# A change to a kernel

A Trainium2 kernel in raw Bass. Each change is traced through the code before it is run; then its result is given, and at the end why.

## The inputs

From the reference program:

~~~python
kernel_name = 'mk_adaln_d2_jaxref_r8_f9ac0c'
~~~

The reference program's inputs, by name, type and shape:

~~~text
L0_attn_J: float32 [4, 1024, 128]
L0_attn_W_Q: float32 [128, 128]
L0_attn_W_K: float32 [128, 128]
L0_attn_gamma: float32 [128]
L0_attn_beta: float32 [128]
L0_ffn_gate_w: float32 [8, 128]
L0_ffn_gate_b: float32 [8]
L0_ffn_w1: float32 [8, 128, 512]
L0_ffn_b1: float32 [8, 512]
L0_ffn_w2: float32 [8, 512, 128]
L0_ffn_b2: float32 [8, 128]
L0_c: float32 [4, 128]
L0_wmod: float32 [128, 768]
L1_attn_W_emb: float32 [2048, 128]
L1_attn_W_anchor: float32 [64, 64]
L1_attn_W_out: float32 [128, 1024]
L1_attn_b_out: float32 [128]
L1_ffn_w1_w: float32 [512, 128]
L1_ffn_w1_s: float32 [512]
L1_ffn_w2_w: float32 [512, 128]
L1_ffn_w2_s: float32 [512]
L1_ffn_h1_w: float32 [512, 512]
L1_ffn_h1_s: float32 [512]
L1_ffn_h2_w: float32 [512, 512]
L1_ffn_h2_s: float32 [512]
L1_ffn_w3_w: float32 [128, 512]
L1_ffn_w3_s: float32 [128]
L1_c: float32 [4, 128]
L1_wmod: float32 [128, 768]
~~~

## The kernel

This version passes the check below. Parts that the changes do not touch are left out, as marked.

~~~python
import itertools
from contextlib import ExitStack
import concourse.bass as bass
from concourse import mybir
ALU = mybir.AluOpType
ACT = mybir.ActivationFunctionType
F32 = mybir.dt.float32
F32R = mybir.dt.float32r
I32 = mybir.dt.int32
U32 = mybir.dt.uint32
X = mybir.AxisListType.X
B, N, D = 4, 1024, 128
T = N // 128
G, GT = 2, 4
GW = GT * 128
E, HC = 8, 4
# ... lines 17 to 22 left out
NT = (B * N * TOP_K + E * (GW - 1)) // GW
DUMMY = E * REGION
NCOL = 9
C1A0, SA0, C1B0, SB0, GA1, GABO, C1B1, SB1, GBS3 = range(NCOL)
NROW = 5
R_GG, R_GBETA, R_GB0, R_C1A1, R_SA1 = range(NROW)
# ... lines 29 to 33 left out
    def __init__(self, sem, jobs, by=1):
        self.sem, self.jobs, self.by = sem, list(jobs), by
        self.at = {job: i for i, job in enumerate(self.jobs)}
# ... lines 37 to 43 left out
    def raise_(self, job):
        assert self.jobs[self.raised % len(self.jobs)] == job, (job, self.jobs[self.raised % len(self.jobs)])
        self.raised += 1
        return self.sem, self.by
class Once:
    def __init__(self, sem, jobs):
        self.sem, self.jobs = sem, list(jobs)
        self.at = {job: i for i, job in enumerate(self.jobs)}
        self.raised = 0
    def done(self, job):
        return self.sem, self.at[job] + 1
    def raise_(self, job):
        assert self.jobs[self.raised] == job, (job, self.jobs[self.raised])
        self.raised += 1
        return self.sem, 1
def build(nc, ins, out):
    ctx = ExitStack()
    with ctx:
        def sb(name, shape, dt=F32):
            return ctx.enter_context(nc.sbuf_tensor(name, shape, dt))
        def sem(name):
            return ctx.enter_context(nc.semaphore(name))
        def f(ap):
            return ap.bitcast(F32)
        xa = sb("xa", [128, B, T, 128])
# ... lines 69 to 74 left out
        onehot = sb("onehot", [32, 1024], F32R)
        rows = sb("rows", [128, B, NROW, 128])
        modt = sb("modt", [128, B, NCOL])
        ident = sb("ident", [128, 128])
        wwt = sb("wwt", [128, 128])
        ltri = sb("ltri", [128, 128], F32R)
        ones_r = sb("ones_r", [128, 128], F32R)
# ... lines 82 to 86 left out
        fs = sb("fs", [128, 4 * HC + 1])
        neghalf = sb("neghalf", [128, T])
        jv = sb("jv", [128, 32])
# ... lines 90 to 102 left out
        pad = sb("pad", [128, 1])
# ... lines 104 to 107 left out
        bout = sb("bout", [128, 1])
        stats = sb("stats", [128, T, 6])
        LNS = ("L0a", "L0i", "L0b", "L1a", "L1b")
        mv = {k: sb(f"mv_{k}", [128, T, 2]) for k in LNS}
        ve = {k: sb(f"ve_{k}", [128, T]) for k in LNS}
        rs = {k: sb(f"rs_{k}", [128, B, T]) for k in LNS}
        nmr = {k: sb(f"nmr_{k}", [128, B, T]) for k in ("L0a", "L0b")}
        silu = sb("silu", [128, 8])
        gs = sb("gs", [128, 128])
        pmean = sb("pmean", [128, 1])
# ... lines 118 to 138 left out
        def at(name, kb, shape, dt=F32):
            return nc.alloc_sbuf_tensor_at(name, shape, dt, offset=arena_at + kb * 1024)
# ... lines 141 to 146 left out
        raw = [at(f"raw{i}", 24 * i, [128, 2, 2, 512]) for i in range(2)]
# ... lines 148 to 152 left out
        oh_f = at("oh_f", 48, [32, 1024])
# ... lines 154 to 159 left out
        pm = at("pm", 76, [128, 2, 128])
        pcat = at("pcat", 77, [128, 2, 128])
        zb = at("zb", 80, [128, 2, T, 128])
        h1T = at("h1T", 88, [128, 2, G, GW])
        h1 = at("h1", 96, [128, 2, T, 128])
        wm = at("wm", 80, [128, 2, 768])
        mod = at("mod", 88, [128, 2, 6, 128])
        all_rows = at("all_rows", 96, [128, NROW, 128])
# ... lines 168 to 173 stand in the diff
        yT = at("yT", 90, [128, 2, GW])
        ended = at("ended", 72, [128, NT, E])
        ended_at = at("ended_at", 79, [128, NT, E])
        mpick = at("mpick", 73, [128, NT, HC, E])
# ... lines 178 to 188 left out
        ps = ctx.enter_context(nc.psum_tensor("ps", [128, 8, 512], F32))
        scratch = nc.dram_tensor("rows_by_batch", (B, NROW * 128), F32, kind="Internal").ap()
# ... lines 191 to 193 left out
        gs2, ts, cs, bs, tiles_ = range(G), range(T), range(HC), range(B), range(NT)
        bgs = [(b, g) for b in bs for g in gs2]
        l_mod, l_mod1, l_ln, l_small, l_rows, l_rows1, l_scr, l_ffn, l_emb, l_dummy, l_pad = (sem(n) for n in
            ("mod_loaded", "mod1_loaded", "gamma_beta_loaded", "small_loaded", "rows_loaded", "rows1_loaded", "rows_written",
             "ffn_loaded", "emb_loaded", "dummy_written", "pads_written"))
        l_x = [sem(f"x_loaded{b}") for b in bs]
        l_w = [sem(f"w_loaded{q}") for q in range(4)]
# ... lines 201 to 208 stand in the diff
        pe_zT, pe_h0 = Once(sem("pe_zT"), bgs), Once(sem("pe_h0"), bgs)
        pe_gram, pe_P = Once(sem("pe_gram"), bs), Once(sem("pe_P"), bs)
# ... lines 211 to 223 stand in the diff
        dve_gt, dve_gap, dve_sel, dve_w = (Once(sem(n), bs) for n in ("dve_gt", "dve_gap", "dve_sel", "dve_w"))
        dve_rank, dve_pos = Once(sem("dve_rank"), bs), Once(sem("dve_pos"), bs)
        dve_tot, dve_meta, dve_ypos = Once(sem("dve_tot"), bs), sem("dve_meta"), sem("dve_ypos")
# ... lines 227 to 230 left out
        mp_x, mp_f, mp_s, mp_y = (Once(sem(n), o) for n, o in
                                  (("mp_x", tiles_), ("mp_f", jcs), ("mp_s", tiles_), ("mp_y", tiles_)))
        ma_hi, ma_gelu, ma_y = (Once(sem(n), o) for n, o in (("ma_hi", tiles_), ("ma_gelu", jcs), ("ma_y", tiles_)))
        md_lo, md_split, md_y = (Once(sem(n), o) for n, o in (("md_lo", tiles_), ("md_split", jcs), ("md_y", tiles_)))
# ... lines 235 to 240 left out
        pe_logits = Events(sem("pe_logits"), ts)
        pe_maxT = Events(sem("pe_maxT"), ts)
        pe_shift = Events(sem("pe_shift"), ts)
        pe_z = Events(sem("pe_z"), ts)
        pe_attnT = Events(sem("pe_attnT"), [(t, h) for t in ts for h in range(2)])
# ... lines 246 to 255 left out
        act_maxT = Events(sem("act_maxT"), ts)
        act_exp = Events(sem("act_exp"), ts)
        act_attnT = Events(sem("act_attnT"), [(t, h) for t in ts for h in range(2)])
# ... lines 259 to 274 left out
        dve_max = Events(sem("dve_max"), ts)
        dve_rec = Events(sem("dve_rec"), ts)
# ... lines 277 to 286 left out
        every = [v for i, v in enumerate(every) if v not in every[:i] and v not in ln_events] + ln_events
# ... lines 288 to 290 left out
                    (1, "h2"): (pe_ffn, (1, "h1", 3))}
        ffn_outs = [j for o in ffn_order for j in ffn_jobs(*o)]
# ... lines 293 to 298 stand in the diff
        L1_PARTS = [(fab, 0, 1024), (fh1, 1024, 2048), (fh2, 3072, 2048), (fy, 5120, 512)]
        def hset(s):
            return hid[:, s] if s < 2 else hidc[:, 0]
        def col(j, b):
            return modt[:, b, j:j + 1]
        def over_tiles(row, b, n):
            return rows[:, b, row, :].unsqueeze(1).broadcast_to([128, n, 128])
# ... lines 306 to 309 left out
        def _(sp):
            def load(dst, src, s):
                sp.dma_start(dst, src).then_inc(s, 16)
            for ev in every:
                sp.sem_inc(ev.sem, ev.credit())
# ... lines 315 to 320 left out
            for dst, src in [(wkq[:, 0, :], ins["W_K"]), (wkq[:, 1, :], ins["W_Q"]), (gatew[:, :], ins["gate_w"]),
                             (bout[:, :], ins["b_out"]), (fs[:, :], ins["scales"]), (b1[:, :], ins["b1"]),
                             (b2[:, :], ins["b2"]), (gateb[:, :], ins["gate_b"].partition_broadcast(128))]:
                load(dst, src, l_small)
            for b in range(1, B):
                load(xa[:, b], by_tile(ins["x"][b]), l_x[b])
            def expert_weights(q):
# ... lines 328 to 339 stand in the diff
            for q in range(4):
                sp.wait_ge(w_lo[q], 2)
                load(wsplit[2 * q:2 * q + 2].rearrange("e p n -> p e n"),
# ... lines 343 to 345 left out
            sp.wait_ge(w_stored[2], 16)
            load(ffn_raw[:, :], ins["ffn"], l_ffn)
            sp.wait_ge(dve_meta, 1)
            sp.nop(nofuse=True)
            row = sp.alloc_register("row")
# ... lines 351 to 354 left out
            def weights(j):
                sp.reg_load(which, expert[0:1, j:j + 1])
                load(f(wbuf[:, j % 3]).rearrange("p w s n -> p (w s n)"),
                     wsplit[bass.ds(sp.snap(which), 1)].rearrange("o p n -> p (o n)"), m_w[j % 3])
# ... lines 359 to 361 left out
            def store_y(j):
                sp.wait_ge(*md_y.done(j))
                load(ydisp[j * GW:(j + 1) * GW, :].rearrange("(p i) d -> p i d", i=GT), ysb[:, j % 2], y_stored[j % 2])
            for q in range(4):
                sp.wait_ge(w_stored[q], 16)
            sp.wait_ge(dve_ypos, 1)
            for j in range(3):
                weights(j)
            sp.wait_ge(l_dummy, 16)
            sp.wait_ge(l_pad, E * 16)
            for b in bs:
                sp.wait_ge(scattered[b], TOP_K * T * 16)
# ... lines 374 to 388 left out
            for b in bs:
                for g in gs2:
                    sp.wait_ge(*dve_res.now(("F", g), b))
                    load(by_tile(out[b])[:, g * GT:(g + 1) * GT, :], xb[:, b % 2, g * GT:(g + 1) * GT, :],
                         out_stored[b % 2][g])
            for i in range(2):
                for g in gs2:
                    sp.wait_ge(out_stored[i][g], 16 * B // 2)
        @block.gpsimd
        def _(pool):
            gp = nc.gpsimd
            gp.memset(ident[:, :], 0.0).then_inc(u_pool, 1)
            gp.memset(ones[:, :], 1.0).then_inc(u_pool, 1)
            gp.memset(ones_f[:, :], 1.0).then_inc(u_pool, 1)
            gp.memset(neghalf[:, :], -0.5).then_inc(u_pool, 1)
            gp.memset(oh_f[:, :], 0.0).then_inc(u_pool, 1)
# ... lines 405 to 414 left out
            gp.memset(zeros[:, :, :], 0.0).then_inc(u_pool, 1)
            def rstd(k, b):
                pool.wait_ge(*dve_var[k].done(b))
                gp.tensor_tensor(rs[k][:, b, :], ve[k][:, :], neghalf[:, :], ALU.pow)\
                    .then_inc(*pool_rs[k].raise_(b))
            def scatter(b, part):
                pool.wait_ge(*act_h1.done((b, 1)))
                pool.wait_ge(*dve_pos.done(b))
                for t in part:
# ... lines 424 to 436 stand in the diff
                    if b and (t, k) == (g * GT, 0):
                        pool.wait_ge(*dve_comb.now(g, b - 1))
                    gp.indirect_dma_start(yb[:, k, t, :], None, ydisp,
# ... lines 440 to 445 left out
            def modulate(g, b):
                pool.wait_ge(*norm["L1a"].now(g, b))
                h = hn[:, g * GT:(g + 1) * GT, :]
                gp.tensor_tensor(h, h, over_tiles(R_C1A1, b, GT), ALU.mult).then_inc(*pool_mul.raise_(g))
                pool.wait_ge(*pool_mul.now(g, b))
                gp.tensor_tensor(h, h, over_tiles(R_SA1, b, GT), ALU.add).then_inc(*pool_h.raise_(g))
# ... lines 452 to 459 left out
            for b in bs:
                more = b + 1 < B
# ... lines 462 to 469 left out
                for t in range(1, T):
# ... lines 471 to 475 left out
                    gp.tensor_tensor(asum, asum, ring[:, 2 * (t % 2):2 * (t % 2) + 2, :]
                                     .rearrange("p a n -> p (a n)"), ALU.add).then_inc(*pool_asum.raise_(t))
# ... lines 478 to 486 left out
                if more:
                    pool.wait_ge(*dve_split.now((1, "ab", HC - 1), b))
# ... lines 489 to 491 left out
        def _(act):
            sc = nc.scalar
            def copy(dst, src, scale=1.0):
                return sc.activation(dst, src, ACT.Copy, scale=scale)
# ... lines 496 to 499 left out
            def from_psum(bank, dst, ev, job, func=ACT.Copy, **kw):
                sc.activation(dst, ps[:, bank, :], func, **kw).then_inc(*ev.raise_(job))
            def expert_hi(q):
                act.wait_ge(l_w[q], 32)
                if q >= 2:
                    act.wait_ge(w_stored[q - 2], 16)
                copy(parts[q % 2][:, :, :, :, :].rearrange("p e w s n -> p w e s n")[:, :, :, 0, :], raw[q % 2][:, :, :, :])\
# ... lines 507 to 513 stand in the diff
                        last.then_inc(*ev.raise_((b, t // GT)))
            def z_made(b):
                if b >= 2:
                    act.wait_ge(*pe_zT.done((b - 2, 1)))
                normalize("L0a", xa[:, b], z[:, b % 2], b, act_z)
# ... lines 519 to 522 left out
            def h0T_out(b, g):
                act.wait_ge(*pe_zT.done((b, g)))
                if b >= 2:
                    act.wait_ge(*pe_jn.done((b - 2, 1)))
                from_psum(z_bank(b, g), h0T[:, b % 2, g, :], act_h0T, (b, g), ACT.Identity, scale=col(C1A0, b), bias=col(SA0, b))
            def h0_out(b, g):
                act.wait_ge(*pe_h0.done((b, g)))
                if b:
                    act.wait_ge(*pe_gram.done(b - 1))
                from_psum(z_bank(b, g), h0[:, g * GT:(g + 1) * GT, :].rearrange("p t d -> p (t d)"), act_h0, (b, g))
            def gram_out(b):
                act.wait_ge(*pe_gram.done(b))
                if b:
                    act.wait_ge(*pe_P.done(b - 1))
                copy(gs[:, :], ps[:, 1, 0:128]).then_inc(*act_gs.raise_(b))
            def h1T_out(b, g):
                act.wait_ge(*pe_zbT.done((b, g)))
                if b >= 2:
                    act.wait_ge(*pe_gate.done(b - 2))
                    act.wait_ge(*pe_h1.done((b - 2, 1)))
                from_psum(7, h1T[:, b % 2, g, :], act_h1T, (b, g), ACT.Identity, scale=col(C1B0, b), bias=col(SB0, b))
            def h1_out(b, g):
                act.wait_ge(*pe_h1.done((b, g)))
                if b >= 2:
                    act.wait_ge(scattered[b - 2], TOP_K * T * 16)
                from_psum(7, h1[:, b % 2, g * GT:(g + 1) * GT, :].rearrange("p t d -> p (t d)"), act_h1, (b, g))
            def tanh(b):
                act.wait_ge(*dve_gap.done(b))
# ... lines 551 to 556 stand in the diff
            load_table(ACT.Tanh)
            def first_half(b):
                for g in gs2:
# ... lines 560 to 593 stand in the diff
            def x_hi(j):
                act.wait_ge(*mp_x.done(j))
                if j >= 2:
                    act.wait_ge(*mp_f.done((j - 2, HC - 1)))
# ... lines 598 to 643 left out
            def hidden(g, part, b, midway=None):
                dst = hset(sets[g, part])
# ... lines 646 to 699 left out
            for b in bs:
                more = b + 1 < B
# ... lines 702 to 757 left out
        def _(dve):
            v = nc.vector
            flat = "p a n -> p (a n)"
            first, second = [sem("dve_chain_a"), 0], [sem("dve_chain_b"), 0]
            chains = {"setup": first, "rows": first, "experts": first, **{b: second for b in bs}}
            def settle(own, ins_):
                chain = chains[own]
                chain[1] += 1
                ins_.then_inc(chain[0], 1)
                dve.wait_ge(chain[0], chain[1])
# ... lines 768 to 779 left out
            def split(own, dst_hi, dst_lo, src, ev, job):
                settle(own, v.tensor_copy(dst_hi, src))
                v.tensor_tensor(dst_lo, src, f(dst_hi), ALU.subtract).then_inc(*ev.raise_(job))
# ... lines 783 to 786 left out
            def over_j(ap, n=E):
                return ap.unsqueeze(1).broadcast_to([128, NT, n])
            def inverse_root(k, b):
                own, y, v_ = "rows", rs[k][:, b, :], ve[k][:, :]
                dve.wait_ge(*dve_var[k].done(b))
                settle(own, v.tensor_scalar(y.bitcast(I32), v_.bitcast(I32), -0.5, ROOT_BITS, ALU.mult, ALU.add))
                for _ in range(3):
# ... lines 794 to 802 stand in the diff
            def minus_mean(k, b):
                if b < POOL_ROOTS[k]:
                    dve.wait_ge(*pool_rs[k].done(b))
                v.scalar_tensor_tensor(nmr[k][:, b, :], mv[k][:, :, 0], -1.0, rs[k][:, b, :], ALU.mult, ALU.mult)\
                    .then_inc(*dve_nmr[k].raise_(b))
            def centred(b):
                own = "rows"
                dve.wait_ge(*pe_P.done(b))
                if b >= 2:
                    dve.wait_ge(*pe_jn.done((b - 2, 1)))
                v.scalar_tensor_tensor(pm[:, b % 2, :], ps[:, 1, 128:256], D ** -0.5, ident[:, :], ALU.mult, ALU.add)\
                    .then_inc(*dve_pm.raise_(b))
# ... lines 815 to 823 stand in the diff
            def inner_stats(b):
                for g in gs2:
# ... lines 826 to 832 stand in the diff
                        last = v.scalar_tensor_tensor(xa[:, b, t, :], jn(t, 4), rs["L0i"][:, b, t:t + 1], xa[:, b, t, :],
                                                      ALU.mult, ALU.add)
                    last.then_inc(*dve_x1.raise_((b, g)))
                dve.wait_ge(*dve_x1.done((b, 1)))
            def second_stats(b):
                v.memset(pad[:, :], 0.0)
                norm_stats("rows", "L0b", 0, [xa[:, b, t, :] for t in ts]).then_inc(*dve_var["L0b"].raise_(b))
            def choose(b):
                own = "rows"
                dve.wait_ge(*pe_gate.done(b))
                v.tensor_tensor(gt[:, :, :], ps[:, 6, GATES].rearrange("p (t e) -> p t e", t=T), over_t(gateb[:, :]),
                                ALU.add).then_inc(*dve_gt.raise_(b))
                dve.wait_ge(*dve_gt.done(b))
                settle(own, v.tensor_reduce(best[:, 0, :], gt[:, :, :], X, ALU.max))
                for k, src in enumerate((gt, g2)):
# ... lines 848 to 851 left out
                    if k == 0:
# ... lines 853 to 856 left out
                        v.tensor_tensor(gap[:, :], best[:, 0, :], best[:, 2, :], ALU.subtract).then_inc(*dve_gap.raise_(b))
                v.tensor_tensor(sel[:, :, :], chosen[:, b, 0], chosen[:, b, 1], ALU.add).then_inc(*dve_sel.raise_(b))
                dve.wait_ge(*dve_sel.done(b))
            def totals(b):
                settle("rows", v.tensor_reduce(tsum[:, :], f(sel[:, :, :]).rearrange("p t e -> p e t"), X, ALU.add))
                dve.wait_ge(*pe_rank.done(b))
                v.tensor_tensor(tot[:, :], f(tot[:, :]), tsum[:, :], ALU.add).then_inc(*dve_tot.raise_(b))
            def weights(b):
                dve.wait_ge(*act_th.done(b))
                v.tensor_scalar(wgt[:, b, 0, :], th[:, :], 0.5, 0.5, ALU.mult, ALU.add)
                v.tensor_scalar(wgt[:, b, 1, :], th[:, :], -0.5, 0.5, ALU.mult, ALU.add).then_inc(*dve_w.raise_(b))
            def positions(b):
                own = "rows"
                dve.wait_ge(*pe_rank.done(b))
                v.tensor_tensor(rank[:, :, :], ps[:, 6, RANKS].rearrange("p (t e) -> p t e", t=T), over_t(erow[:, :]),
                                ALU.add).then_inc(*dve_rank.raise_(b))
                dve.wait_ge(*dve_rank.done(b))
                settle(own, v.tensor_tensor(place[:, :, :, :], chosen[:, b],
                                            rank[:, :, :].unsqueeze(1).broadcast_to([128, TOP_K, T, E]), ALU.mult))
                settle(own, v.tensor_reduce(posf[:, b], place[:, :, :, :], X, ALU.add))
                v.tensor_copy(pos[:, b], posf[:, b]).then_inc(*dve_pos.raise_(b))
            def plan_tiles():
# ... lines 879 to 909 left out
                v.tensor_reduce(b2sel[:, :], ended_at[:, :, :], X, ALU.add).then_inc(dve_meta, 1)
            def y_positions():
# ... lines 912 to 917 left out
                settle(own, v.tensor_reduce(movedf[:, :], moved[:, :, :], X, ALU.add))
                settle(own, v.tensor_tensor(movedf[:, :], movedf[:, :], posf[:, :, :, :].rearrange("p b k t -> p (b k t)"),
                                            ALU.add))
                v.tensor_copy(ypos[:, :, :, :].rearrange("p b k t -> p (b k t)"), movedf[:, :]).then_inc(dve_ypos, 1)
            def remainders(q, i):
                dve.wait_ge(*w_hi.done(q))
# ... lines 924 to 969 stand in the diff
            v.tensor_scalar(tot[:, :], jv[:, 0:E], 0.0, None, ALU.mult)
# ... lines 971 to 1014 stand in the diff
                w, at_, n = L1_PARTS[i]
                dve.wait_ge(*f_hi.done(i))
                v.tensor_tensor(w[:, 1, :], ffn_raw[:, at_:at_ + n], f(w[:, 0, :]), ALU.subtract).then_inc(f_lo, 1)
# ... lines 1018 to 1021 left out
            def split_expert(j, c):
# ... lines 1023 to 1026 left out
                if c in ACT_HI:
                    v.tensor_tensor(lo, ring[:, c, :], f(hi), ALU.subtract).then_inc(*md_split.raise_((j, c)))
# ... lines 1029 to 1062 left out
            def normalized(k, g, b):
                dve.wait_ge(*root[k].now(g, b))
                for i in range(GT):
                    t = g * GT + i
                    dst = hn[:, t, :] if k == "L1a" else misc[:, g, i * 128:(i + 1) * 128]
# ... lines 1068 to 1112 left out
            def hidden(g, part, b, midway=None):
                if (g, part) in set_free:
                    ev, job = set_free[g, part]
                    dve.wait_ge(*ev.now(job, b))
                dst = hset(sets[g, part])
# ... lines 1118 to 1154 left out
            settle("rows", v.tensor_reduce(flag[:, :], ps[0:1, 0, 0:128], X, ALU.max))
            settle("rows", v.tensor_scalar(flag[:, :], flag[:, :], 0.0, None, ALU.is_gt))
# ... lines 1157 to 1165 left out
            for b in bs:
                more = b + 1 < B
# ... lines 1168 to 1225 left out
        def _(pe):
            te = nc.tensor
# ... lines 1228 to 1231 left out
            def three(out_, w, x, first, last_, all_=True):
                te.matmul(out_, w(0), x(0), start=first, stop=False)
                if not all_:
                    return te.matmul(out_, w(0), x(1), start=False, stop=last_)
                te.matmul(out_, w(0), x(1), start=False, stop=False)
                return te.matmul(out_, w(1), x(0), start=False, stop=last_)
            def tiles(x, g):
                return [x[:, t, :] for t in range(g * GT, (g + 1) * GT)]
# ... lines 1240 to 1246 stand in the diff
                    pe.wait_ge(*act_h0.done((b - 1, g if b < 2 else 1)))
                transposes(z_bank(b, g), tiles(z[:, b % 2], g)).then_inc(*pe_zT.raise_((b, g)))
            def h0_back(b, g):
                pe.wait_ge(*act_h0T.done((b, g if b < 2 else 1)))
                if g and b >= 2:
                    pe.wait_ge(*act_h0.done((b, 0)))
                transposes(z_bank(b, g), quarters(h0T[:, b % 2, g, :])).then_inc(*pe_h0.raise_((b, g)))
            def gram(b):
                if b:
                    pe.wait_ge(*dve_pm.done(b - 1))
                for g in gs2:
                    pe.wait_ge(*act_h0.done((b, g)))
                    for t in range(g * GT, (g + 1) * GT):
                        last = te.matmul(ps[:, 1, 0:128], h0[:, t, :], h0[:, t, :], start=t == 0, stop=t == T - 1)
                last.then_inc(*pe_gram.raise_(b))
            def product(b):
                pe.wait_ge(*act_gs.done(b))
                te.matmul(ps[:, 1, 128:256], wwt[:, :], gs[:, :], start=True, stop=True).then_inc(*pe_P.raise_(b))
            def first_half(b):
                for g in gs2:
                    z_transposed(b, g)
                for g in gs2:
                    h0_back(b, g)
                gram(b)
                product(b)
# ... lines 1272 to 1276 left out
            def jn_raw(b):
                pe.wait_ge(*dve_pm.done(b))
                if b:
                    pe.wait_ge(*dve_var["L0i"].done(b - 1))
                for g in gs2:
                    rows_times(b, 2, pm[:, b % 2, :], g, pe_raw)
            def jn_centred(b):
                pe.wait_ge(*dve_pcat.done(b))
                for g in gs2:
                    if b:
# ... lines 1287 to 1293 stand in the diff
                    pe.wait_ge(*act_h0.done((1, 1)))
                transposes(7, tiles(zb[:, b % 2], g)).then_inc(*pe_zbT.raise_((b, g)))
# ... lines 1296 to 1307 left out
            def ranks(b):
# ... lines 1309 to 1311 left out
                r_ = ps[:, 6, RANKS]
                last = te.matmul(r_, ltri[:, :], sel[:, :, :].rearrange("p t e -> p (t e)"), start=True, stop=False)
                for t in range(T - 1):
                    n = T - 1 - t
                    last = te.matmul(r_[:, (t + 1) * E:], ones_r[:, :],
                                     sel[:, t, :].unsqueeze(1).broadcast_to([128, n, E]),
                                     start=False, stop=False, skip_group_check=True)
                last = te.matmul(r_, ones_r[:, :], tot[:, :].unsqueeze(1).broadcast_to([128, T, E]),
# ... lines 1320 to 1364 stand in the diff
            pe.wait_ge(*dve_tot.done(B - 1))
            pe.wait_ge(*dve_rank.done(B - 1))
            te.matmul(ps[:, 6, COUNTS], ones_r[:, :], tot[:, :], start=True, stop=True).then_inc(pe_cnt, 1)
# ... lines 1368 to 1472 left out
            def first_layer(g, b, all_):
                pe.wait_ge(*dve_hT.now(("ffn", g), b))
                for c in cs:
                    for k in "ab":
                        pe.wait_ge(*bank_read((g, k, c), b))
                        at_ = ("ab".index(k) * HC + c) * 128
                        three(ps[:, ffn_bank(g, k, c), :], lambda i: fab[:, i, at_:at_ + 128], lambda i: hT[:, i, g, :],
                              True, True, all_).then_inc(*pe_ffn.raise_((g, k, c)))
            def hidden_layer(g, part, w, src, b, all_, midway=None):
                x = hset(sets[g, src])
                for pair in range(2):
                    if pair and midway:
                        midway()
                    for kc in cs:
                        pe.wait_ge(*dve_split.now((g, src, kc), b))
                        for o in (2 * pair, 2 * pair + 1):
                            if kc == 0:
                                pe.wait_ge(*bank_read((g, part, o), b))
                            at_ = kc * 512 + o * 128
# ... lines 1492 to 1544 left out
            def second_layer(all_):
# ... lines 1546 to 1551 left out
                for b in bs:
                    more = b + 1 < B
# ... lines 1554 to 1636 left out
~~~

## The check

Each version is built for the chip and then run in the instruction-level simulator with its race detector on. The run must end, and the outputs must be finite and agree with the reference within bounds. A version can fail by a data race, a semaphore race, a deadlock, NaN or inf, wrong values, a read of memory that it has not written, or a refusal by the build. The simulator fills memory that was never written with NaN and refuses most reads of bytes that still belong to an earlier tile.

## Change 1, to the kernel above

~~~diff
--- before.py
+++ after.py
@@ -168,6 +168,7 @@
         work = at("work", 99, [128, 4, 128])
         gb_rows = at("gb_rows", 101, [128, 2, 128])
         wkq = at("wkq", 102, [128, 2, 128])
+        first_rows = at("first_rows", 103, [128, 2, 128])
         wbuf = at("wbuf", 56, [128, 3, 2, 2, 512], F32R)
         xs = at("xs", 80, [128, 3, GT, 128])
         ysb = at("ysb", 86, [128, 2, GT, 128])
@@ -201,8 +202,9 @@
         w_stored = [sem(f"w_stored{q}") for q in range(4)]
         scattered = [sem(f"scattered{b}") for b in bs]
         u_pool, u_silu = sem("consts_made"), sem("silu_made")
-        pe_setup = Once(sem("pe_setup"), ["raw0", "raw1", "ww", "cols", "iota"])
-        dve_setup = Once(sem("dve_setup"), ["mod", "rows", "modt", "wwt", "consts", "jv"])
+        pe_setup = Once(sem("pe_setup"), ["cols0", "raw0", "raw1", "ww", "rows", "cols"])
+        dve_setup = Once(sem("dve_setup"), ["modt0", "wwt", "consts", "rows", "modt", "jv"])
+        act_raw, pool_rows, pool_mod = Once(sem("act_raw"), range(2)), Once(sem("pool_rows"), range(2)), sem("pool_mod")
         w_hi, w_lo = Once(sem("w_hi"), range(4)), [sem(f"w_lo{q}") for q in range(4)]
         f_hi, f_lo = Once(sem("f_hi"), range(4)), sem("f_lo")
         u_emb, u_anch, u_anch_hi, u_vout = (sem(n) for n in ("emb_made", "anch_made", "anch_hi", "vout_made"))
@@ -211,13 +213,14 @@
         pe_raw, pe_jn = Once(sem("pe_raw"), bgs), Once(sem("pe_jn"), bgs)
         pe_zbT, pe_h1 = Once(sem("pe_zbT"), bgs), Once(sem("pe_h1"), bgs)
         pe_gate, pe_rank, pe_cnt = Once(sem("pe_gate"), bs), Once(sem("pe_rank"), bs), sem("pe_cnt")
-        act_z, act_zb = Once(sem("act_z"), bgs), Once(sem("act_zb"), bgs)
+        act_z, act_zb = Once(sem("act_z"), bgs[1:]), Once(sem("act_zb"), bgs[1:])
+        dve_z = Once(sem("dve_z"), ["z", "zb"])
         act_h0T, act_h0 = Once(sem("act_h0T"), bgs), Once(sem("act_h0"), bgs)
         act_h1T, act_h1 = Once(sem("act_h1T"), bgs), Once(sem("act_h1"), bgs)
         act_gs, act_th = Once(sem("act_gs"), bs), Once(sem("act_th"), bs)
         dve_var = {k: Once(sem(f"dve_var_{k}"), bs) for k in ("L0a", "L0i", "L0b")}
         dve_nmr = {k: Once(sem(f"dve_nmr_{k}"), bs) for k in ("L0a", "L0b")}
-        POOL_ROOTS = {"L0a": B, "L0i": B, "L0b": 1}
+        POOL_ROOTS = {"L0a": 3, "L0i": 2, "L0b": 1}
         pool_rs = {k: Once(sem(f"pool_rs_{k}"), range(n)) for k, n in POOL_ROOTS.items()}
         dve_pm, dve_pcat = Once(sem("dve_pm"), bs), Once(sem("dve_pcat"), bs)
         dve_x1 = Once(sem("dve_x1"), bgs)
@@ -293,6 +296,10 @@
         FFN_BANKS = 6
         def ffn_bank(*job):
             return 2 + (ffn_outs.index(job) + 1) % FFN_BANKS
+        def z_done(b, g):
+            return act_z.done((b, g)) if b or g else dve_z.done("z")
+        def zb_done(b, g):
+            return act_zb.done((b, g)) if b or g else dve_z.done("zb")
         def z_bank(b, g):
             return 7 if g and b < 2 else 0
         GATES, RANKS, COUNTS = slice(0, T * E), slice(T * E, 2 * T * E), slice(2 * T * E, 2 * T * E + E)
@@ -328,12 +335,13 @@
                 for i, w in enumerate(("w1", "w2")):
                     load(raw[q % 2][:, i].rearrange("p e n -> p (e n)"), ins[w][:, q * 1024:(q + 1) * 1024], l_w[q])
             expert_weights(0)
-            sp.wait_ge(*dve_setup.done("rows"))
-            load(scratch.rearrange("b (r d) -> b r d", r=NROW), all_rows[0:B], l_scr)
-            sp.wait_ge(l_scr, 16)
-            for first, s in ((True, l_rows), (False, l_rows1)):
-                r = slice(0, R_GB0) if first else slice(R_GB0, NROW)
-                load(rows[:, :, r, :], scratch.rearrange("b (r d) -> b r d", r=NROW)[:, r, :].partition_broadcast(128), s)
+            for i, s in enumerate((l_rows, l_rows1)):
+                r = (slice(0, R_GB0), slice(R_GB0, NROW))[i]
+                there = scratch.rearrange("b (r d) -> b r d", r=NROW)[:, r, :]
+                sp.wait_ge(*pool_rows.done(i))
+                load(there, all_rows[0:B, r], l_scr)
+                sp.wait_ge(l_scr, 16 * (i + 1))
+                load(rows[:, :, r, :], there.partition_broadcast(128), s)
             expert_weights(1)
             sp.wait_ge(u_pool, 10)
             load(disp[DUMMY:DUMMY + GW, :].rearrange("(p i) d -> p i d", i=GT), zeros[:, :, :], l_dummy)
@@ -424,13 +432,37 @@
                     for k in range(TOP_K):
                         gp.indirect_dma_start(disp, bass.IndirectOffsetOnAxis(pos[:, b, k, t:t + 1].bitcast(U32), 0),
                                               h1[:, b % 2, t, :], None).then_inc(scattered[b], 16)
-            for k, b in (("L0a", 0), ("L0a", 1), ("L0a", 2), ("L0i", 0), ("L0a", 3), ("L0b", 0), ("L0i", 1)):
+            done = [0]
+            def settled(ins_):
+                done[0] += 1
+                ins_.then_inc(pool_mod, 1)
+                pool.wait_ge(pool_mod, done[0])
+            def modulation(l):
+                pool.wait_ge(*act_raw.done(l))
+                mj = mod[0:B, l].rearrange("p (a j) d -> p j a d", a=2)
+                w_ = work[0:B]
+                settled(gp.tensor_scalar(mj[:, 1], mj[:, 1], 1.0, None, ALU.add))
+                settled(gp.tensor_scalar(w_[:, 0:2, :], mj[:, 2], 0.0, 2.0, ALU.is_ge, ALU.mult))
+                settled(gp.tensor_scalar(w_[:, 0:2, :], w_[:, 0:2, :], -1.0, None, ALU.add))
+                settled(gp.tensor_tensor(w_[:, 2:4, :], w_[:, 0:2, :], mj[:, 2], ALU.mult))
+                settled(gp.tensor_scalar(w_[:, 2:4, :], w_[:, 2:4, :], 0.25, None, ALU.max))
+                settled(gp.tensor_tensor(mj[:, 2], w_[:, 0:2, :], w_[:, 2:4, :], ALU.mult))
+            r_ = all_rows[0:B]
+            rstd("L0a", 0)
+            modulation(0)
+            pool.wait_ge(l_ln, 32)
+            settled(gp.tensor_tensor(r_[:, R_GG, :], mod[0:B, 0, 2, :], gb_rows[0:B, 0, :], ALU.mult))
+            gp.tensor_tensor(r_[:, R_GBETA, :], mod[0:B, 0, 2, :], gb_rows[0:B, 1, :], ALU.mult)\
+                .then_inc(*pool_rows.raise_(0))
+            rstd("L0a", 1)
+            modulation(1)
+            settled(gp.tensor_copy(r_[:, R_GB0, :], mod[0:B, 0, 5, :]))
+            settled(gp.tensor_copy(r_[:, R_C1A1, :], mod[0:B, 1, 1, :]))
+            gp.tensor_copy(r_[:, R_SA1, :], mod[0:B, 1, 0, :]).then_inc(*pool_rows.raise_(1))
+            for k, b in (("L0i", 0), ("L0b", 0), ("L0i", 1), ("L0a", 2)):
                 rstd(k, b)
             for b in bs:
-                scatter(b, range(0, 4))
-                if b + 2 < B:
-                    rstd("L0i", b + 2)
-                scatter(b, range(4, T))
+                scatter(b, ts)
             def gather(b, places):
                 for t, k in places:
                     g = t // GT
@@ -507,7 +539,7 @@
                     .then_inc(*w_hi.raise_(q))
             def normalize(k, src, dst, b, ev):
                 act.wait_ge(*dve_nmr[k].done(b))
-                for t in ts:
+                for t in ts if b else range(GT, T):
                     last = sc.activation(dst[:, t, :], src[:, t, :], ACT.Identity, scale=rs[k][:, b, t:t + 1],
                                          bias=nmr[k][:, b, t:t + 1])
                     if t % GT == GT - 1:
@@ -551,6 +583,11 @@
                 if b:
                     act.wait_ge(*dve_w.done(b - 1))
                 sc.activation(th[:, :], gap[:, :], ACT.Tanh, scale=0.5).then_inc(*act_th.raise_(b))
+            def raw_out(l):
+                act.wait_ge(*pe_setup.done(f"raw{l}"))
+                for j in range(2):
+                    last = copy(mod[0:B, l, 3 * j:3 * j + 3, :].rearrange("p j d -> p (j d)"), ps[0:B, 2 + 2 * l + j, 0:384])
+                last.then_inc(*act_raw.raise_(l))
             act.wait_ge(l_mod, 32)
             sc.activation(silu[:, :], silu[:, :], ACT.Silu).then_inc(u_silu, 1)
             act.wait_ge(u_pool, 5)
@@ -560,34 +597,28 @@
                     h0T_out(b, g)
                 for g in gs2:
                     h0_out(b, g)
+                gram_out(b)
+            raw_out(0)
             z_made(0)
+            raw_out(1)
+            act.wait_ge(*dve_setup.done("modt0"))
+            first_half(0)
+            z_made(1)
+            first_half(1)
             act.wait_ge(*dve_setup.done("modt"))
-            first_half(0)
-            gram_out(0)
-            z_made(1)
-            z_made(2)
-            first_half(1)
-            gram_out(1)
             for b in bs:
-                more = b + 2 < B
                 zb_made(b)
                 for g in gs2:
                     h1T_out(b, g)
-                    if more:
-                        h0T_out(b + 2, g)
-                if b + 1 < B:
-                    expert_hi((0, 1, 3)[b])
+                if b + 2 < B:
+                    z_made(b + 2)
                 for g in gs2:
                     h1_out(b, g)
-                    if more:
-                        h0_out(b + 2, g)
-                if more:
-                    gram_out(b + 2)
-                if b == 0:
-                    z_made(3)
                 tanh(b)
-                if b == 1:
-                    expert_hi(2)
+                if b + 2 < B:
+                    first_half(b + 2)
+                for q in ((0,), (1,), (2, 3), ())[b]:
+                    expert_hi(q)
             act.wait_ge(l_ffn, 16)
             for i, (w, at_, n) in enumerate(L1_PARTS):
                 copy(w[:, 0, :], ffn_raw[:, at_:at_ + n]).then_inc(*f_hi.raise_(i))
@@ -794,9 +825,23 @@
                     settle(own, v.tensor_tensor(newton[:, 0, :], y, v_, ALU.mult))
                     settle(own, v.scalar_tensor_tensor(newton[:, 1, :], newton[:, 0, :], -0.5, y, ALU.mult, ALU.mult))
                     settle(own, v.scalar_tensor_tensor(y, newton[:, 1, :], 1.5, y, ALU.add, ALU.mult))
+            def norm_ready(k, b):
+                if b >= POOL_ROOTS[k]:
+                    inverse_root(k, b)
+                minus_mean(k, b)
+            def half_normalized(k, dst, job):
+                for t in range(GT):
+                    last = v.tensor_scalar(dst[:, 0, t, :], xa[:, 0, t, :], rs[k][:, 0, t:t + 1], nmr[k][:, 0, t:t + 1],
+                                           ALU.mult, ALU.add)
+                last.then_inc(*dve_z.raise_(job))
             def beta(b):
                 dve.wait_ge(*act_z.done((b, 1)))
-                settle("rows", v.tensor_tensor(xa[:, b], xa[:, b], over_tiles(R_GBETA, b, T), ALU.add))
+                if b == 0:
+                    dve.wait_ge(*dve_z.done("z"))
+                row = over_tiles(R_GBETA, b, T) if b else first_rows[:, 1, :].unsqueeze(1).broadcast_to([128, T, 128])
+                if b == 1:
+                    dve.wait_ge(l_rows, 16)
+                settle("rows", v.tensor_tensor(xa[:, b], xa[:, b], row, ALU.add))
             def first_stats(b):
                 dve.wait_ge(l_x[b], 16)
                 norm_stats("rows", "L0a", 0, [xa[:, b, t, :] for t in ts]).then_inc(*dve_var["L0a"].raise_(b))
@@ -815,9 +860,8 @@
                 dve.wait_ge(*dve_pm.done(b))
                 settle(own, v.tensor_reduce(pmean[:, :], pm[:, b % 2, :], X, ALU.add))
                 settle(own, v.tensor_scalar(pmean[:, :], pmean[:, :], -1.0 / D, None, ALU.mult))
-                if b == 0:
-                    dve.wait_ge(l_rows, 16)
-                v.scalar_tensor_tensor(pcat[:, b % 2, :], pm[:, b % 2, :], pmean[:, :], rows[:, b, R_GG, :], ALU.add, ALU.mult)\
+                v.scalar_tensor_tensor(pcat[:, b % 2, :], pm[:, b % 2, :], pmean[:, :],
+                                       rows[:, b, R_GG, :] if b else first_rows[:, 0, :], ALU.add, ALU.mult)\
                     .then_inc(*dve_pcat.raise_(b))
             def jn(t, bank):
                 return ps[:, bank + t // GT, (t % GT) * 128:(t % GT + 1) * 128]
@@ -826,7 +870,8 @@
                     dve.wait_ge(*pe_raw.done((b, g)))
                 norm_stats("rows", "L0i", 0, [jn(t, 2) for t in ts]).then_inc(*dve_var["L0i"].raise_(b))
             def residual_1(b):
-                dve.wait_ge(*pool_rs["L0i"].done(b))
+                if b < POOL_ROOTS["L0i"]:
+                    dve.wait_ge(*pool_rs["L0i"].done(b))
                 for g in gs2:
                     dve.wait_ge(*pe_jn.done((b, g)))
                     for t in range(g * GT, (g + 1) * GT):
@@ -924,46 +969,36 @@
                 v.tensor_tensor(parts[q % 2][:, :, i, 1, :], raw[q % 2][:, i], f(parts[q % 2][:, :, i, 0, :]),
                                 ALU.subtract).then_inc(w_lo[q], 1)
             first_stats(0)
-            minus_mean("L0a", 0)
-            def modulation(l):
-                m = mod[0:B, l]
-                for j in range(2):
-                    last = v.tensor_copy(m[:, 3 * j:3 * j + 3, :].rearrange("p j d -> p (j d)"), ps[0:B, 2 * l + j, 0:384])
-                settle("setup", last)
-                mj = m.rearrange("p (a j) d -> p j a d", a=2)
-                w_ = work[0:B]
-                v.tensor_scalar(mj[:, 1], mj[:, 1], 1.0, None, ALU.add)
-                v.tensor_scalar(w_[:, 0:2, :], mj[:, 2], 0.0, 2.0, ALU.is_ge, ALU.mult)
-                settle("setup", v.scalar_tensor_tensor(w_[:, 2:4, :], mj[:, 2], -1.0, mj[:, 2], ALU.mult, ALU.max))
-                settle("setup", v.tensor_scalar(w_[:, 2:4, :], w_[:, 2:4, :], 0.25, None, ALU.max))
-                settle("setup", v.scalar_tensor_tensor(mj[:, 2], w_[:, 0:2, :], -1.0, w_[:, 2:4, :], ALU.add, ALU.mult))
-            dve.wait_ge(*pe_setup.done("raw0"))
-            modulation(0)
-            dve.wait_ge(*pe_setup.done("raw1"))
-            modulation(1)
-            dve.wait_ge(l_ln, 32)
-            v.memset(pad[:, :], 0.0).then_inc(*dve_setup.raise_("mod"))
-            r_ = all_rows[0:B]
-            v.tensor_tensor(r_[:, R_GG, :], mod[0:B, 0, 2, :], gb_rows[0:B, 0, :], ALU.mult)
-            v.tensor_tensor(r_[:, R_GBETA, :], mod[0:B, 0, 2, :], gb_rows[0:B, 1, :], ALU.mult)
-            v.tensor_copy(r_[:, R_GB0, :], mod[0:B, 0, 5, :])
-            v.tensor_copy(r_[:, R_C1A1, :], mod[0:B, 1, 1, :])
-            v.tensor_copy(r_[:, R_SA1, :], mod[0:B, 1, 0, :]).then_inc(*dve_setup.raise_("rows"))
-            dve.wait_ge(l_small, 8 * 16)
-            dve.wait_ge(*pe_setup.done("cols"))
-            pt = ps[:, 1, 0:8 * B].rearrange("p (j b) -> p b j", b=B)
-            v.tensor_copy(modt[:, :, C1A0:GA1 + 1], pt[:, :, 0:5])
-            v.tensor_scalar(modt[:, :, GABO], pt[:, :, 4], bout[:, :], None, ALU.mult)
-            v.tensor_copy(modt[:, :, C1B1:SB1 + 1], pt[:, :, 5:7])
-            v.tensor_scalar(modt[:, :, GBS3], pt[:, :, 7], fs[:, 4 * HC:4 * HC + 1], None, ALU.mult).then_inc(*dve_setup.raise_("modt"))
+            dve.wait_ge(*pe_setup.done("cols0"))
+            pt = ps[:, 1, 0:2 * B].rearrange("p (j b) -> p b j", b=B)
+            v.tensor_scalar(modt[:, :, C1A0], pt[:, :, 0], 1.0, None, ALU.add)
+            v.tensor_copy(modt[:, :, SA0], pt[:, :, 1]).then_inc(*dve_setup.raise_("modt0"))
+            norm_ready("L0a", 0)
+            half_normalized("L0a", z, "z")
             dve.wait_ge(*pe_setup.done("ww"))
-            v.tensor_copy(wwt[:, :], ps[:, 4, 0:128]).then_inc(*dve_setup.raise_("wwt"))
+            v.tensor_copy(wwt[:, :], ps[:, 6, 0:128]).then_inc(*dve_setup.raise_("wwt"))
             dve.wait_ge(u_pool, 9)
             v.tensor_copy(ltri[:, :], tri_f[:, :])
             v.tensor_copy(ones_r[:, :], ones_f[:, :]).then_inc(*dve_setup.raise_("consts"))
-            v.tensor_copy(onehot[:, :], oh_f[:, :])
-            dve.wait_ge(*pe_setup.done("iota"))
-            settle("setup", v.tensor_copy(jv[:, :], ps[:, 5, 0:32]))
+            first_stats(1)
+            dve.wait_ge(*pe_setup.done("rows"))
+            v.tensor_copy(first_rows[:, :, :].rearrange("p r d -> p (r d)"), ps[:, 6, 0:256])\
+                .then_inc(*dve_setup.raise_("rows"))
+            dve.wait_ge(*dve_setup.done("rows"))
+            centred(0)
+            norm_ready("L0a", 1)
+            beta(0)
+            inner_stats(0)
+            dve.wait_ge(l_small, 8 * 16)
+            dve.wait_ge(*pe_setup.done("cols"))
+            pt = ps[:, 6, 0:6 * B].rearrange("p (j b) -> p b j", b=B)
+            v.tensor_copy(modt[:, :, C1B0:GA1 + 1], pt[:, :, 0:3])
+            v.tensor_scalar(modt[:, :, GABO], pt[:, :, 2], bout[:, :], None, ALU.mult)
+            v.tensor_copy(modt[:, :, C1B1:SB1 + 1], pt[:, :, 3:5])
+            v.tensor_scalar(modt[:, :, GBS3], pt[:, :, 5], fs[:, 4 * HC:4 * HC + 1], None, ALU.mult).then_inc(*dve_setup.raise_("modt"))
+            settle("setup", v.tensor_copy(jv[:, :], ps[:, 6, 128:160]))
+            residual_1(0)
+            second_stats(0)
             v.tensor_scalar(order[:, :], jv[:, 0:E], -1.0, float(E), ALU.mult, ALU.add)
             v.tensor_scalar(erow[:, :], jv[:, 0:E], float(REGION), None, ALU.mult)
             v.tensor_scalar(thr[:, :], jv[:, 0:E], float(GW), None, ALU.mult)
@@ -971,44 +1006,38 @@
             v.tensor_tensor(upto[:, :, :], jv[:, 0:E].unsqueeze(1).broadcast_to([128, E, E]),
                             jv[:, 0:E].unsqueeze(2).broadcast_to([128, E, E]), ALU.is_le).then_inc(*dve_setup.raise_("jv"))
             dve.wait_ge(*dve_setup.done("jv"))
+            norm_ready("L0b", 0)
+            half_normalized("L0b", zb, "zb")
+            centred(1)
+            beta(1)
+            inner_stats(1)
+            v.tensor_copy(onehot[:, :], oh_f[:, :])
+            first_stats(2)
             def both(q):
                 for i in range(2):
                     remainders(q, i)
-            first_stats(1)
-            minus_mean("L0a", 1)
-            centred(0)
-            first_stats(2)
-            beta(0)
-            inner_stats(0)
-            minus_mean("L0a", 2)
-            first_stats(3)
-            residual_1(0)
-            second_stats(0)
-            minus_mean("L0a", 3)
-            centred(1)
-            minus_mean("L0b", 0)
-            beta(1)
-            inner_stats(1)
             for b in bs:
+                choose(b)
+                if b == 0:
+                    norm_ready("L0a", 2)
                 if b + 1 < B:
                     residual_1(b + 1)
-                choose(b)
+                positions(b)
                 if b + 1 < B:
                     second_stats(b + 1)
-                    inverse_root("L0b", b + 1)
-                    minus_mean("L0b", b + 1)
-                positions(b)
+                    norm_ready("L0b", b + 1)
+                totals(b)
+                weights(b)
+                if b == 0:
+                    first_stats(3)
+                    norm_ready("L0a", 3)
+                for q in ((0,), (1,), (2, 3), ())[b]:
+                    both(q)
                 if b + 2 < B:
                     centred(b + 2)
-                if b + 1 < B:
-                    both((0, 1, 3)[b])
-                if b + 2 < B:
                     beta(b + 2)
                     inner_stats(b + 2)
-                totals(b)
-                weights(b)
-                if b == 1:
-                    both(2)
+                    inverse_root("L0i", b + 2)
             plan_tiles()
             y_positions()
             for i in range(4):
@@ -1240,7 +1269,7 @@
             def quarters(x):
                 return [x[:, t * 128:(t + 1) * 128] for t in range(GT)]
             def z_transposed(b, g):
-                pe.wait_ge(*act_z.done((b, g)))
+                pe.wait_ge(*z_done(b, g))
                 if g and b >= 2:
                     pe.wait_ge(*act_h0T.done((b, 0)))
                 elif b:
@@ -1287,7 +1316,7 @@
                         pe.wait_ge(*dve_x1.done((b - 1, g)))
                     rows_times(b, 4, pcat[:, b % 2, :], g, pe_jn)
             def zb_transposed(b, g):
-                pe.wait_ge(*act_zb.done((b, g)))
+                pe.wait_ge(*zb_done(b, g))
                 if g or b:
                     pe.wait_ge(*(act_h1T.done((b, 0)) if g else act_h1.done((b - 1, 1))))
                 else:
@@ -1320,45 +1349,61 @@
                                  start=False, stop=True)
                 last.then_inc(*pe_rank.raise_(b))
             pe.wait_ge(u_silu, 1)
+            for j, at_ in enumerate((1, 0)):
+                last = te.matmul(ps[:, 1, j * B:(j + 1) * B], wm[:, 0, at_ * 128:(at_ + 1) * 128], silu[:, 0:4],
+                                 start=True, stop=True)
+            last.then_inc(*pe_setup.raise_("cols0"))
             for l in range(2):
                 if l:
                     pe.wait_ge(l_mod1, 16)
                 for j in range(2):
-                    last = te.matmul(ps[0:B, 2 * l + j, 0:384], silu[:, 4 * l:4 * l + 4],
+                    last = te.matmul(ps[0:B, 2 + 2 * l + j, 0:384], silu[:, 4 * l:4 * l + 4],
                                      wm[:, l, 384 * j:384 * (j + 1)], start=True, stop=True)
                 last.then_inc(*pe_setup.raise_(f"raw{l}"))
             pe.wait_ge(l_small, 8 * 16)
-            te.matmul(ps[:, 4, 0:128], wkq[:, 0, :], wkq[:, 1, :], start=True, stop=True).then_inc(*pe_setup.raise_("ww"))
+            te.matmul(ps[:, 6, 0:128], wkq[:, 0, :], wkq[:, 1, :], start=True, stop=True).then_inc(*pe_setup.raise_("ww"))
             pe.wait_ge(u_pool, 7)
-            pe.wait_ge(*dve_setup.done("mod"))
-            for j, (l, at_) in enumerate([(0, 1), (0, 0), (0, 4), (0, 3), (1, 2), (1, 4), (1, 3), (1, 5)]):
-                last = te.transpose(ps[:, 1, j * B:(j + 1) * B], mod[0:B, l, at_, :], ident[0:B, 0:B])
-            last.then_inc(*pe_setup.raise_("cols"))
-            pe.wait_ge(*dve_setup.done("consts"))
-            te.matmul(ps[:, 5, 0:128], ones_r[:, :], ltri[:, :], start=True, stop=True).then_inc(*pe_setup.raise_("iota"))
+            for g in gs2:
+                z_transposed(0, g)
+            for g in gs2:
+                h0_back(0, g)
+            pe.wait_ge(*pool_rows.done(0))
             pe.wait_ge(*dve_setup.done("wwt"))
-            pe.wait_ge(*dve_setup.done("modt"))
-            first_half(0)
+            te.matmul(ps[:, 6, 0:256], ident[0:B, 0:1].broadcast_to([B, 128]),
+                      all_rows[0:B, 0:2, :].rearrange("p r d -> p (r d)"), start=True, stop=True)\
+                .then_inc(*pe_setup.raise_("rows"))
+            gram(0)
+            product(0)
             jn_raw(0)
             jn_centred(0)
-            first_half(1)
+            for g in gs2:
+                z_transposed(1, g)
+            pe.wait_ge(*pool_rows.done(1))
+            pe.wait_ge(*dve_setup.done("rows"))
+            for j, (l, at_) in enumerate([(0, 4), (0, 3), (1, 2), (1, 4), (1, 3), (1, 5)]):
+                te.transpose(ps[:, 6, j * B:(j + 1) * B], mod[0:B, l, at_, :], ident[0:B, 0:B])
+            pe.wait_ge(*dve_setup.done("consts"))
+            te.matmul(ps[:, 6, 128:256], ones_r[:, :], ltri[:, :], start=True, stop=True).then_inc(*pe_setup.raise_("cols"))
+            for g in gs2:
+                h0_back(1, g)
+            gram(1)
+            product(1)
             jn_raw(1)
             jn_centred(1)
             pe.wait_ge(*dve_setup.done("jv"))
             for b in bs:
                 for g in gs2:
                     zb_transposed(b, g)
-                    if b + 2 < B:
-                        z_transposed(b + 2, g)
                 gates(b)
                 for g in gs2:
                     h1_back(b, g)
-                    if b + 2 < B:
-                        h0_back(b + 2, g)
-                if b + 2 < B:
-                    gram(b + 2)
                 ranks(b)
                 if b + 2 < B:
+                    for g in gs2:
+                        z_transposed(b + 2, g)
+                    for g in gs2:
+                        h0_back(b + 2, g)
+                    gram(b + 2)
                     product(b + 2)
                     jn_raw(b + 2)
                     jn_centred(b + 2)
~~~

### Trace

1. The diff, hunk by hunk.
 - Arena: `first_rows` at 103 KiB, 1 KiB per partition.
 - Semaphores: `pe_setup` and `dve_setup` get new job orders. `act_raw`, `pool_rows`, `pool_mod` and `dve_z` are new. `act_z` and `act_zb` lose job (0,0). `POOL_ROOTS` becomes 3/2/1.
 - Helpers: `z_done` and `zb_done`.
 - SP: the scratch round trip splits into rows 0:2 (`l_rows`) and 2:5 (`l_rows1`), gated by `pool_rows`.
 - Pool: does `modulation`, fills `all_rows`, and its `rstd` order changes.
 - ACT: `normalize` skips tiles 0..3 for b=0. `raw_out` copies banks 2..5 to `mod`. The main order changes.
 - DVE: `norm_ready`, `half_normalized`, `beta`, `centred` and `residual_1` change, and so do setup and the loop.
 - PE: setup moves to banks 1, 2..5 and 6. A row-0 broadcast matmul is added, and the loop is reordered.

2. Space. `wkq` is 102..103 KiB and `first_rows` is 103..104. `h1` at 96 is [128,2,8,128], 8 KiB, so it already reaches 104. The new tile stays inside that extent. `h1[:,1]` (100..104) is written by `h1_out(1, g)`. The last read of `first_rows` is in `beta(0)`, before `dve_setup` "modt", which ACT awaits before any `h1_out`. No overlap hazard here.

3. Once orders. PE raises cols0, raw0, raw1, ww, rows, cols. That matches the list. DVE raises modt0, wwt, consts, rows, modt, jv, which matches too. `dve_z` is raised z, then zb. `normalize` for b=0 runs t=4..7 and raises only (0,1), the first entry of `bgs[1:]`. The assertions hold.

4. Does startup deadlock? PE runs cols0, raw0, raw1 and ww without needing DVE. DVE passes cols0, then needs the Pool's `rstd("L0a", 0)`, which needs only `first_stats(0)`. ACT does `raw_out(0)`, `z_made(0)`, `raw_out(1)`. Pool `modulation(0)` needs `act_raw` 1. PE's "rows" matmul needs `pool_rows` 1 and wwt. Pool `rstd("L0a", 1)` needs DVE `first_stats(1)`, which precedes DVE's wait on "rows". PE's "cols" needs `z_made(1)`, whose nmr comes from `norm_ready("L0a", 1)`, before DVE's wait on "cols". No cycle shows in the printed lines.

5. PSUM. Bank 6 holds ww (0:128), read by DVE before it raises wwt. PE waits wwt before writing 0:256, and waits `dve_setup` "rows" before the transposes. Banks 2..5 are read by `raw_out`, and `jn_raw(0)` follows `gram(0)`, which needs `act_h0`, issued on ACT after both `raw_out` calls. The stationary `ident[0:B, 0:1]` broadcast is 1 at row 0 only, so both output rows equal batch 0's. The values are right.

6. DVE, the first new normalization. `norm_ready("L0a", 0)` takes b=0 < 3 and calls `minus_mean`. That waits `pool_rs`, then writes `nmr[k][:, b, :]` with `.then_inc(*dve_nmr[k].raise_(b))`. The next DVE instruction is in `half_normalized`: `v.tensor_scalar(dst[:, 0, t, :], xa[:, 0, t, :], rs[k][:, 0, t:t + 1], nmr[k][:, 0, t:t + 1], ...)`. Does anything make DVE wait for its own write of `nmr`? `minus_mean` ends at the increment, `norm_ready` adds nothing, and `half_normalized` contains no wait. ACT's `normalize` does wait `dve_nmr[k].done(b)`. The DVE copy of that work does not.

7. Is queue order enough there? The Trainium skill's VectorE page says the drain between ops does not make a same-engine read-after-write safe, and that a [P,1] value used as the next op's scalar operand is read stale unless a semaphore or another op intervenes. Here t=0 follows the writer directly. The kernel's own `settle` (increment, then wait) guards such pairs elsewhere, for instance in `centred` around `pmean`. Nothing orders this write against this read. The same shape recurs for `norm_ready("L0b", 0)` followed by `half_normalized("L0b", zb, "zb")`. This is a race on every schedule.

8. The removed wait. The old `centred` had `if b == 0: dve.wait_ge(l_rows, 16)`. The new one has no `l_rows` wait and reads `rows[:, b, R_GG, :] if b else first_rows[:, 0, :]`. The new wait sits in `beta` under `if b == 1`. DVE order is `centred(1)`, `beta(1)`. So `centred(1)` reads `rows[:, 1, R_GG, :]`, which the DMA to `rows` writes, before any wait on `l_rows`. Could an earlier wait cover it? Its waits are `pe_P.done(1)` and `dve_pm`. Those lead back through Gram, `h0` and modt0. `pool_rows` is upstream of the DMA, not downstream. `l_small` and `l_x` come from other loads, which SP issues before the one into `rows`. Nothing covers it, so this is a second unordered pair. In time the DMA probably lands long before, so its values are likely right while the order is missing.

9. `all_rows` reuse. The second scratch transfer reads 97..98.5 KiB, and ACT's `h1_out(0, 0)` writes 96..98. Its printed waits are `pe_h1.done` alone. Before the change one transfer read all rows, and `centred(0)` awaited `l_rows`, which came after it. Now a wait on `l_scr` 32 or `l_rows1` would prove that read done, and no printed wait on either lies on the path to `h1_out(0, 0)`. Part of the PE path (`gates`, `h1_back`) is left out, so this stays a suspicion.

10. Other accesses. `zb[:, 0, 0:4]` (80..82) overlies `wm`, whose last PE readers precede "cols", which DVE has awaited. `h1T[:, 0]` (88..92) overlies `mod`. ACT waits "modt", downstream of the transposes and of `pool_rows` 2. Pool's ops each settle through `pool_mod`, and none touches PSUM. `residual_1(b)` for b>=2 reads `rs` after `inverse_root`, whose steps all settle. These close.

11. Weighing. Startup reaches step 6's pair first, and it is unordered on every schedule. Step 8 is an independent unordered DMA-to-DVE pair. Stale or NaN data could follow from step 6, but the race detector is expected to report the access itself. The forecast is a data race on `nmr["L0a"]`, with `rows` next.

Verdict before the run: it fails with a data race (chance of passing: 3 in 100).

### Result

The version failed with a data race.

~~~text
RaceCondition: Single-core race (core 0)
READ(nmr_L0a) without proper synchronization with prior op WRITE(nmr_L0a) which is DVE instruction #21, but this READ is only synchronized with DVE instructions through #18.
Prior Instruction I-3010 : DVE TensorScalarPtr wait:S[pool_rs_L0a]>=1 out=[dt.float32@nmr_L0a_set:[[32, 128], [1, 8]]] in=[dt.float32@mv_L0a_set:[[16, 128], [2, 8]], -1, dt.float32@rs_L0a_set:[[32, 128], [1, 8]]] op0=AluOpType.mult reverse0=False op1=AluOpType.mult reverse1=False apply_transpose=False is_tensor_scalar_addr=False is_scalar_tensor_tensor=True is_tensor_tensor_scan=False negate_second_output=False  update:S[dve_nmr_L0a]++1
Current Instruction I-3011 : DVE TensorScalarPtr out=[dt.float32@z_67_set:[[2048, 128], [1, 128]]] in=[dt.float32@xa_set:[[4096, 128], [1, 128]], dt.float32@rs_L0a_set:[[32, 128], [1, 1]], dt.float32@nmr_L0a_set:[[32, 128], [1, 1]]] op0=AluOpType.mult reverse0=False op1=AluOpType.add reverse1=False apply_transpose=False is_tensor_scalar_addr=False is_scalar_tensor_tensor=False is_tensor_tensor_scan=False negate_second_output=False 
~~~

## Trying a fix

Step 6 found it: DVE #21 is `minus_mean` writing `nmr_L0a`, and I-3011 is tile 0 of `half_normalized`, synchronized only through #18. That helper needs the `dve_nmr` wait, which also serves `L0b`. Steps 8 and 9 name two more missing orders: `l_rows` before `centred(1)`, and `l_scr` at 32 before ACT overwrites `all_rows`.

~~~diff
--- before.py
+++ after.py
@@ -607,4 +607,5 @@
             first_half(1)
             act.wait_ge(*dve_setup.done("modt"))
+            act.wait_ge(l_scr, 32)
             for b in bs:
                 zb_made(b)
@@ -831,4 +832,5 @@
                 minus_mean(k, b)
             def half_normalized(k, dst, job):
+                dve.wait_ge(*dve_nmr[k].done(0))
                 for t in range(GT):
                     last = v.tensor_scalar(dst[:, 0, t, :], xa[:, 0, t, :], rs[k][:, 0, t:t + 1], nmr[k][:, 0, t:t + 1],
@@ -840,6 +842,4 @@
                     dve.wait_ge(*dve_z.done("z"))
                 row = over_tiles(R_GBETA, b, T) if b else first_rows[:, 1, :].unsqueeze(1).broadcast_to([128, T, 128])
-                if b == 1:
-                    dve.wait_ge(l_rows, 16)
                 settle("rows", v.tensor_tensor(xa[:, b], xa[:, b], row, ALU.add))
             def first_stats(b):
@@ -861,4 +861,6 @@
                 settle(own, v.tensor_reduce(pmean[:, :], pm[:, b % 2, :], X, ALU.add))
                 settle(own, v.tensor_scalar(pmean[:, :], pmean[:, :], -1.0 / D, None, ALU.mult))
+                if b == 1:
+                    dve.wait_ge(l_rows, 16)
                 v.scalar_tensor_tensor(pcat[:, b % 2, :], pm[:, b % 2, :], pmean[:, :],
                                        rows[:, b, R_GG, :] if b else first_rows[:, 0, :], ALU.add, ALU.mult)\
~~~

Each half normalization now waits for its own `nmr` write, `centred(1)` waits for the loaded rows and `beta(1)` follows it. The two scratch stores raise `l_scr` to exactly 32 and depend on ACT only through `raw_out`, which ACT issues before the new wait, so no cycle forms. The first race stopped the check early, so a further fault in the reordered loop or in overlays among the left-out lines could still show. Passing looks somewhat more likely than not. Chance of passing: 66 in 100.

The patched version passed the check.

The run confirms that the patched version passes; it was not run on a chip. The patch cures the printed race with a `dve_nmr` wait that the read needs, for `L0a` and `L0b`. The waits on `l_rows` and `l_scr` came in the same patch, so this pass proves neither alone. The `l_scr` wait stands before `zb_made(0)` and `h1T_out(0, g)`, which do not write `all_rows`; that overlap is given up, and `h1_out` for b=0 would be a narrower place. Two sentences of the try said too much. Step 9 named a suspicion, not an established missing order. The scratch stores also depend on ACT's Silu: `u_silu` leads to PE's "cols0" and "ww", which DVE awaits before the `first_stats(1)` that Pool's `rstd("L0a", 1)` needs. ACT issues the Silu before the new wait too, so it is still true that no cycle forms.

## Why change 1 failed

The deciding rule is in the Trainium skill's VectorE page: the drain does not make a same-engine read-after-write safe, and a [P,1] scalar operand was measured stale in the very next op. Before the change ACT did this normalization behind its own `dve_nmr` wait. A chip would likely be harmed at t=0; the page says one intervening op removed the staleness, so t=1 to 3 are less exposed.

The trace in hindsight. Steps 6 and 7 decided it. Step 10 overstates one point: not every Pool op settles through `pool_mod`, since the `R_GBETA` product and the `R_SA1` copy raise `pool_rows` and `rstd` raises `pool_rs`. Step 7's `L0b` recurrence had the same missing wait, and the wait in `half_normalized` closes it as well; the failing run stopped before reaching it.

Step 8's second fault is absent from the patched version, where the `l_rows` wait moved from `beta` into `centred`, ahead of the `rows` read. Step 9's suspicion, which rested partly on left-out PE lines, is met there by the ACT wait for `l_scr` at 32. The failing run showed neither as a race, and a pass with both waits in place does not show that either was one. The results settle only the `nmr_L0a` pair.

To carry over. When work moves from one engine to the engine that produces its operands, look for the cross-engine wait that is lost, and give every read of what that engine wrote itself a wait or an explicit drain that covers the write. This holds for a tile as for a [P,1] operand, and for an earlier writer as for the instruction just before; a scalar operand written by the instruction just before is the case most exposed on a chip. When a DMA or its consumer is split or moved, check that its completion wait still precedes the first read, and the first overwrite of its source.
